# A change to a kernel

A Trainium2 kernel in Tile. Each change is traced through the code before it is run; then its result is given, and at the end why.

## The inputs

From the reference program:

~~~python
kernel_name = 'mk_adaln_d2_jaxref_r8_7e34f6'
~~~

The reference program's inputs, by name, type and shape:

~~~text
L0_attn_x: float32 [8, 256, 128]
L0_attn_W_qkv: float32 [128, 384]
L0_attn_b_qkv: float32 [384]
L0_attn_W_out: float32 [128, 128]
L0_attn_b_out: float32 [128]
L0_ffn_Wfc_s: float32 [128, 512]
L0_ffn_bfc_s: float32 [512]
L0_ffn_Wproj_s: float32 [512, 128]
L0_ffn_bproj_s: float32 [128]
L0_ffn_Wr: float32 [128, 8]
L0_ffn_Wfc: float32 [8, 128, 512]
L0_ffn_bfc: float32 [8, 512]
L0_ffn_Wproj: float32 [8, 512, 128]
L0_ffn_bproj: float32 [8, 128]
L0_c: float32 [8, 128]
L0_wmod: float32 [128, 768]
L1_attn_w_q: float32 [16, 64, 128]
L1_attn_w_k: float32 [16, 64, 128]
L1_attn_w_v: float32 [16, 64, 128]
L1_attn_w_o: float32 [128, 1024]
L1_ffn_gate_w: float32 [128, 16]
L1_ffn_gate_b: float32 [16]
L1_ffn_shared_wg: float32 [128, 64]
L1_ffn_shared_wu: float32 [128, 64]
L1_ffn_shared_wd: float32 [64, 128]
L1_ffn_experts_wg: float32 [16, 128, 64]
L1_ffn_experts_wu: float32 [16, 128, 64]
L1_ffn_experts_wd: float32 [16, 64, 128]
L1_c: float32 [8, 128]
L1_wmod: float32 [128, 768]
~~~

## The kernel

This version passes the check below. Parts that the changes do not touch are left out, as marked.

~~~python
import math
from contextlib import ExitStack
import concourse.bass as bass
import concourse.tile as tile
from concourse import mybir
from concourse.masks import make_causal_mask, make_identity
from concourse._compat import with_exitstack
F32 = mybir.dt.float32
BF16 = mybir.dt.bfloat16
AF = mybir.ActivationFunctionType
ALU = mybir.AluOpType
AX = mybir.AxisListType
P = 128
B, S = 8, 256
NT = B * S
TW = 512
NW = NT // TW
NTT = NT // P
H = 16
NG = H // 4
D0, D1 = 8, 64
E0, FC = 8, 4
E1, I1 = 16, 64
EPS = 1e-5
MASKED = -1e30
R_MIN, R_MAX = 1e-30, 1e20
@with_exitstack
def general_path(ctx: ExitStack, tc: tile.TileContext, i: dict, out: bass.AP):
    nc = tc.nc
    const = ctx.enter_context(tc.tile_pool(name="const", bufs=1))
    w1p = ctx.enter_context(tc.tile_pool(name="w1", bufs=1))
    xp = ctx.enter_context(tc.tile_pool(name="x", bufs=1))
    lnp = ctx.enter_context(tc.tile_pool(name="ln", bufs=2))
    small = ctx.enter_context(tc.tile_pool(name="small", bufs=4))
    ps = ctx.enter_context(tc.tile_pool(name="ps", bufs=1, space=bass.MemoryType.PSUM))
    def ps_a(shape, name):
        return ps.tile(shape, F32, tag="a", bufs=3, name=name)
    def ps_b(shape, name):
        return ps.tile(shape, F32, tag="b", bufs=2, name=name)
    def ps_c(shape, name):
        return ps.tile(shape, F32, tag="c", bufs=1, name=name)
    def ps_d(shape, name):
        return ps.tile(shape, F32, tag="d", bufs=2, name=name)
    turn = [0]
    def evacuate(dst, src):
        turn[0] += 1
        if turn[0] % 2:
            nc.vector.tensor_copy(dst, src)
        else:
            nc.scalar.copy(dst, src)
    def load(pool, name, eng):
        t = pool.tile(list(i[name].shape), F32, tag=name, name=name)
        eng.dma_start(out=t, in_=i[name])
        return t
    cT = [load(const, f"c{n}", nc.sync) for n in range(2)]
    x = []
    for w in range(NW):
        xw = xp.tile([P, TW], F32, tag=f"x{w}", name=f"x{w}")
        nc.sync.dma_start(out=xw, in_=i["x"][:, bass.ts(w, TW)])
        x.append(xw)
    h = [xp.tile([P, TW], F32, tag=f"h{w}", name=f"h{w}") for w in range(NW)]
    kb = [xp.tile([P, H * S], F32, tag=f"kb{n}", name=f"kb{n}") for n in range(2)]
    l0 = ExitStack()
    w0p = l0.enter_context(tc.tile_pool(name="w0", bufs=1))
# ... lines 65 to 69 left out
    ident = const.tile([P, P], F32, name="ident")
    make_identity(nc, ident)
    identb = const.tile([P, P], BF16, name="identb")
    nc.vector.tensor_copy(identb, ident)
    maskb = const.tile([P, P], BF16, name="maskb")
    make_causal_mask(nc, maskb, MASKED)
    eps = const.tile([P, 1], F32, name="eps")
    nc.vector.memset(eps, EPS)
    hm = const.tile([P, H], F32, name="hm")
    nc.gpsimd.memset(hm, 1.0)
    for base, cm, step in ((0, 1, -D0), (D0 - 1, -1, D0)):
        nc.gpsimd.affine_select(
            out=hm, in_=hm, compare_op=ALU.is_ge, fill=0.0, base=base,
            pattern=[[step, H]], channel_multiplier=cm,
        )
    rank = const.tile([P, E1], F32, name="rank")
# ... lines 86 to 88 left out
    wfc = w0p.tile([P, 1 + E0, FC * P], F32, name="wfc")
    wproj = w0p.tile([P, 1 + E0, FC, P], F32, name="wproj")
# ... lines 91 to 98 left out
    gate_b = w1p.tile([P, E1], F32, name="gate_b")
    nc.sync.dma_start(out=gate_b, in_=i["gate_b"].partition_broadcast(P))
    def modulation(n):
        sc = small.tile([P, B], F32, tag="sc", name=f"sc{n}")
        nc.scalar.activation(sc, cT[n], AF.Silu)
        mp = ps_c([P, 6, B], f"mp{n}")
        for k in range(6):
            nc.tensor.matmul(out=mp[:, k, :], lhsT=wmod[n][:, bass.ts(k, P)], rhs=sc, start=True, stop=True)
        md = const.tile([P, 6, B], F32, tag=f"md{n}", name=f"md{n}")
        nc.vector.tensor_copy(md, mp)
        for k in (1, 4):
            nc.vector.tensor_scalar_add(md[:, k, :], md[:, k, :], 1.0)
        for k in (2, 5):
            neg = small.tile([P, B], F32, tag="neg", name=f"neg{n}{k}")
            sign = small.tile([P, B], F32, tag="sign", name=f"sign{n}{k}")
            g = md[:, k, :]
            nc.vector.tensor_scalar(neg, g, -1.0, None, ALU.mult)
            nc.vector.tensor_scalar(sign, g, 0.0, 2.0, ALU.is_ge, ALU.mult)
            nc.vector.tensor_tensor(neg, neg, g, ALU.max)
            nc.vector.tensor_scalar(neg, neg, 0.25, None, ALU.max)
            nc.vector.scalar_tensor_tensor(g, sign, -1.0, neg, ALU.add, ALU.mult)
        return md
    md = [modulation(n) for n in range(2)]
    def layernorm(w, m, ks, kc, tag):
        nt = TW // P
        xt = ps_b([P, nt, P], f"xt{tag}")
        for j in range(nt):
            nc.tensor.transpose(xt[:, j, :], x[w][:, bass.ts(j, P)], ident)
        st = small.tile([P, nt, 6], F32, tag="st", name=f"st{tag}")
        mv = small.tile([P, nt, 2], F32, tag="mv", name=f"mv{tag}")
        for j in range(nt):
            nc.vector.bn_stats(st[:, j, :], xt[:, j, :])
            nc.vector.bn_aggr(mv[:, j, :], st[:, j, :])
        rstd = small.tile([P, nt, 1], F32, tag="rstd", name=f"rstd{tag}")
        nc.scalar.activation(rstd, mv[:, :, 1:2], AF.Sqrt, bias=eps)
        nc.vector.reciprocal(rstd, rstd)
        xn = lnp.tile([P, nt, P], F32, tag="xn", name=f"xn{tag}")
        for j in range(nt):
            nc.vector.tensor_scalar(xn[:, j, :], xt[:, j, :], mv[:, j, 0:1], rstd[:, j, :], ALU.subtract, ALU.mult)
        nt_ps = ps_b([P, TW], f"nt{tag}")
        for j in range(nt):
            nc.tensor.transpose(nt_ps[:, bass.ts(j, P)], xn[:, j, :], ident)
        for j in range(TW // S):
            b = w * (TW // S) + j
            c = bass.ts(j, S)
            nc.vector.tensor_scalar(
                h[w][:, c], nt_ps[:, c], m[:, kc, b : b + 1], m[:, ks, b : b + 1], ALU.mult, ALU.add
            )
    def batch_cols(tiles, b):
        return tiles[b * S // TW][:, bass.ds(b * S % TW, S)]
    def attention(pool, dh, project, scores, finish, layer):
        state = {}
        def stage_scores(b, g, part):
            if part == 0:
                state["sums", b, g] = small.tile([P, 8], F32, tag="sums", name=f"sums{layer}_{b}_{g}")
# ... lines 154 to 159 left out
            nm = small.tile([P, nh], F32, tag="nm", name=f"nm{tag}")
            nc.vector.tensor_reduce(nm, sc, AX.X, ALU.max, negate=True)
            pe = pool.tile([P, nh, nk], F32, tag="pe", bufs=3, name=f"pe{tag}")
# ... lines 163 to 169 left out
        def stage_transpose(b, g, part):
            tag = f"{layer}_{b}_{g}_{part}"
            pe = state.pop(("pe", b, g, part)).rearrange("p a k -> p (a k)")
            tp = ps_b([P, 4, P], f"tp{tag}")
            for j in range(4):
                nc.tensor.transpose(tp[:, j, :], pe[:, bass.ts(j, P)], ident)
            pt = pool.tile([P, 4, P], F32, tag="pt", bufs=3, name=f"pt{tag}")
            evacuate(pt, tp)
            state["pt", b, g, part] = pt
        def stage_values(b, g, part):
            pt = state.pop(("pt", b, g, part))
            v = state["v", b]
            if part == 0:
                state["o", b, g] = ps_c([P, 2, 4, dh], f"o{layer}_{b}_{g}")
                if g == 0:
                    state["osb", b] = pool.tile([P, 2, H, dh], F32, tag="osb", bufs=2, name=f"osb{layer}_{b}")
# ... lines 186 to 200 left out
            if part == 2:
                rs = small.tile([P, 2, 4, 1], F32, tag="rs", name=f"rs{layer}_{b}_{g}")
                sums = state.pop(("sums", b, g))
                nc.vector.reciprocal(rs.rearrange("p a k o -> p (a k o)"), sums)
                nc.vector.tensor_tensor(
                    state["osb", b][:, :, 4 * g : 4 * g + 4, :], state.pop(("o", b, g)),
                    rs.to_broadcast([P, 2, 4, dh]), ALU.mult,
                )
                if g == NG - 1:
                    finish(b, state.pop(("osb", b)))
        units = [(b, g, part) for b in range(B) for g in range(NG) for part in range(3)]
        state["v", 0] = project(0)
        for n in range(len(units) + 2):
            if n < len(units):
                b, g, part = units[n]
                stage_scores(b, g, part)
                if (g, part) == (1, 0) and b + 1 < B:
                    state["v", b + 1] = project(b + 1)
            if 1 <= n <= len(units):
                stage_transpose(*units[n - 1])
            if n >= 2:
                stage_values(*units[n - 2])
    def add_mask(sc, cols):
        n = sc.shape[1]
        nc.tensor.matmul(
            out=sc[:, :, cols], lhsT=identb, rhs=maskb.unsqueeze(1).to_broadcast([P, n, P]),
            start=False, stop=True,
        )
    def top2_weights(pool, p, ne, tag):
        shape = [P, NTT, ne]
        rk = rank[:, E1 - ne :].unsqueeze(1).to_broadcast(shape)
        work = pool.tile(shape, F32, tag="tw", name=f"tw{tag}")
        eq = pool.tile(shape, F32, tag="teq", name=f"teq{tag}")
        sel = pool.tile(shape, F32, tag="tsel", name=f"tsel{tag}")
        best = [pool.tile([P, NTT, 1], F32, tag=f"tb{k}", name=f"tb{k}{tag}") for k in range(2)]
        top = pool.tile([P, NTT, 1], F32, tag="ttop", name=f"ttop{tag}")
# ... lines 237 to 252 left out
    def router_logits(wr, ne, tag):
        lg = ps_c([P, NTT, ne], f"lg{tag}")
        for j in range(NTT):
            w, c = divmod(j * P, TW)
            nc.tensor.matmul(out=lg[:, j, :], lhsT=h[w][:, bass.ds(c, P)], rhs=wr, start=True, stop=True)
        return lg
    def gate_rows(pool, gates, tag):
        nt, ne = gates.shape[1], gates.shape[2]
        gm = pool.tile([P, nt, ne, P // ne], F32, tag="gm", bufs=2, name=f"gm{tag}")
        nc.gpsimd.tensor_copy(gm, gates.unsqueeze(3).to_broadcast([P, nt, ne, P // ne]))
        gp = ps_b([P, nt, P], f"gp{tag}")
        for j in range(nt):
            nc.tensor.transpose(gp[:, j, :], gm[:, j].rearrange("p a m -> p (a m)"), ident)
        return gp.rearrange("p a m -> p (a m)")
    for w in range(NW):
        layernorm(w, md[0], 0, 1, f"0a{w}")
    with tc.tile_pool(name="at0", bufs=2) as ap0:
        qT, kbd = {}, {}
        def project0(b):
            hb = batch_cols(h, b)
            qk = ps_d([P, 2, S], f"qk0_{b}")
            for k in range(2):
                nc.tensor.matmul(out=qk[:, k, :], lhsT=wqkv[:, bass.ts(k, P)], rhs=hb, start=True, stop=True)
            q = ap0.tile([P, S], F32, tag="q", name=f"q0_{b}")
            nc.vector.tensor_scalar(q, qk[:, 0, :], bqkv[:, 0:1], 1.0 / math.sqrt(D0), ALU.add, ALU.mult)
            k = ap0.tile([P, S], F32, tag="k", name=f"k0_{b}")
            nc.vector.tensor_scalar(k, qk[:, 1, :], bqkv[:, 1:2], None, ALU.add)
            kd = kb[b % 2].rearrange("p (n t) -> p n t", n=H)
            for n in range(H):
                nc.gpsimd.tensor_scalar(kd[:, n, :], k, hm[:, n : n + 1], 1.0, ALU.mult, ALU.mult)
            vp = ps_d([P, 2, P], f"vp0_{b}")
            for j in range(2):
                nc.tensor.matmul(
                    out=vp[:, j, :], lhsT=hb[:, bass.ts(j, P)], rhs=wqkv[:, bass.ts(2, P)], start=True, stop=True
                )
            v = ap0.tile([P, 2, P], F32, tag="v", name=f"v0_{b}")
            nc.vector.tensor_copy(v, vp)
            qT[b], kbd[b] = q, kd
            return v
        def scores0(sc, b, head, part):
            nh, nk = sc.shape[1], sc.shape[2]
            nc.tensor.matmul(
                out=sc, lhsT=qT[b][:, bass.ts(min(part, 1), P)], rhs=kbd[b][:, head : head + nh, 0:nk],
                start=True, stop=False,
            )
            add_mask(sc, bass.ds(nk - P, P))
        def finish0(b, osb):
            tp = ps_b([P, 2, P], f"ot0_{b}")
            for j in range(2):
                nc.tensor.transpose(tp[:, j, :], osb[:, j].rearrange("p n d -> p (n d)"), ident)
            aT = ap0.tile([P, S], F32, tag="aT", name=f"aT0_{b}")
            nc.vector.tensor_scalar(aT, tp.rearrange("p j t -> p (j t)"), bqkv[:, 2:3], None, ALU.add)
            y = ps_d([P, S], f"y0_{b}")
            nc.tensor.matmul(out=y, lhsT=wout, rhs=aT, start=True, stop=True)
            t = ap0.tile([P, S], F32, tag="t", name=f"t0_{b}")
            nc.vector.tensor_scalar(t, y, bout, md[0][:, 2, b : b + 1], ALU.add, ALU.mult)
            xb = batch_cols(x, b)
            nc.vector.tensor_tensor(xb, xb, t, ALU.add)
# ... lines 311 to 313 left out
    for w in range(NW):
        layernorm(w, md[0], 3, 4, f"0b{w}")
    with tc.tile_pool(name="ff0", bufs=2) as fp0, tc.tile_pool(name="rt0", bufs=1) as rp0:
        lg = router_logits(l0_wr, E0, "0")
        shape = [P, NTT, E0]
        pr = rp0.tile(shape, F32, name="pr0")
        red = rp0.tile([P, NTT, 1], F32, name="red0")
# ... lines 321 to 328 left out
        def ffn0_hidden(w, e):
            gb = None
            if e:
                gp = gate_rows(fp0, gates0[:, bass.ts(w, TW // P), e - 1 : e], f"0_{w}_{e}")
                gb = fp0.tile([P, TW], F32, tag="gb", name=f"gb0_{w}_{e}")
                nc.vector.tensor_copy(gb, gp)
            hs = fp0.tile([P, FC, TW], F32, tag="hs", name=f"hs0_{w}_{e}")
            for c in range(FC):
                hp = ps_a([P, TW], f"hp0_{w}_{e}_{c}")
                nc.tensor.matmul(out=hp, lhsT=wfc[:, e, bass.ts(c, P)], rhs=h[w], start=True, stop=True)
                nc.scalar.activation(hs[:, c, :], hp, AF.Gelu_apprx_tanh, bias=bfc[:, e, c : c + 1])
            return hs, gb
        def ffn0_project(w, e, hs, gb):
# ... lines 342 to 344 left out
            if e == 0:
                accs[w] = fp0.tile([P, TW], F32, tag="acc", name=f"acc0_{w}")
                nc.vector.tensor_scalar(accs[w], y, bproj[:, 0:1], None, ALU.add)
            else:
                t = fp0.tile([P, TW], F32, tag="t", name=f"tf0_{w}_{e}")
                nc.vector.scalar_tensor_tensor(t, y, bproj[:, e : e + 1], gb, ALU.add, ALU.mult)
                nc.vector.tensor_tensor(accs[w], accs[w], t, ALU.add)
            if e == E0:
                for j in range(TW // S):
# ... lines 354 to 357 left out
                    )
        jobs = [(w, e) for w in range(NW) for e in range(1 + E0)]
        ready = None
        for n in range(len(jobs) + 1):
            done, ready = ready, ffn0_hidden(*jobs[n]) if n < len(jobs) else None
            if n:
                ffn0_project(*jobs[n - 1], *done)
    l0.close()
    for w in range(NW):
        layernorm(w, md[1], 0, 1, f"1a{w}")
    NC1 = H // 2
    with tc.tile_pool(name="at1", bufs=2) as ap1:
        qT1 = {}
        kd1 = [k.rearrange("p (c n t) -> p c n t", c=NC1, n=2) for k in kb]
        def project1(b):
            hb = batch_cols(h, b)
            q = ap1.tile([P, NC1, S], F32, tag="q", name=f"q1_{b}")
            kd = kd1[b % 2]
            v = ap1.tile([P, 2, H * D1], F32, tag="v", name=f"v1_{b}")
            for c in range(0, NC1, 2):
                qp = ps_d([P, 2, S], f"qp1_{b}_{c}")
                for k in range(2):
                    nc.tensor.matmul(
                        out=qp[:, k, :], lhsT=w1["wq1"][:, bass.ts(c + k, P)], rhs=hb, start=True, stop=True
                    )
                nc.scalar.mul(q[:, c : c + 2, :], qp, 1.0 / math.sqrt(D1))
                kp = ps_d([P, 2, S], f"kp1_{b}_{c}")
                for k in range(2):
                    nc.tensor.matmul(
                        out=kp[:, k, :], lhsT=w1["wk1"][:, bass.ts(c + k, P)], rhs=hb, start=True, stop=True
                    )
                for k in range(2):
                    r = slice(k * D1, (k + 1) * D1)
                    evacuate(kd[r, c : c + 2, k, :], kp[r])
            for j in range(2):
                for k in range(2):
                    vp = ps_d([P, 512], f"vp1_{b}_{j}_{k}")
                    nc.tensor.matmul(
                        out=vp, lhsT=hb[:, bass.ts(j, P)], rhs=w1["wv1"][:, bass.ts(k, 512)], start=True, stop=True
                    )
                    evacuate(v[:, j, bass.ts(k, 512)], vp)
            qT1[b] = q
            return v
        def scores1(sc, b, head, part):
            nk = sc.shape[2]
            for k in range(sc.shape[1] // 2):
                c = head // 2 + k
                pair = sc[:, 2 * k : 2 * k + 2, :]
                nc.tensor.matmul(
                    out=pair, lhsT=qT1[b][:, c, bass.ts(min(part, 1), P)], rhs=kd1[b % 2][:, c, :, 0:nk],
                    start=True, stop=False,
                )
                add_mask(pair, bass.ds(nk - P, P))
        def finish1(b, osb):
            aT = ap1.tile([P, NC1, S], F32, tag="aT", name=f"aT1_{b}")
            for c in range(0, NC1, 2):
                tp = ps_b([P, 2, S], f"ot1_{b}_{c}")
                for k in range(2):
                    for j in range(2):
                        src = osb[:, j, 2 * (c + k) : 2 * (c + k) + 2, :].rearrange("p n d -> p (n d)")
                        nc.tensor.transpose(tp[:, k, bass.ts(j, P)], src, ident)
                evacuate(aT[:, c : c + 2, :], tp)
            y = ps_d([P, S], f"y1_{b}")
            for c in range(NC1):
                nc.tensor.matmul(out=y, lhsT=w1["wo1"][:, c, :], rhs=aT[:, c, :], start=(c == 0), stop=(c == NC1 - 1))
            xb = batch_cols(x, b)
            nc.vector.scalar_tensor_tensor(xb, y, md[1][:, 2, b : b + 1], xb, ALU.mult, ALU.add)
        attention(ap1, D1, project1, scores1, finish1, 1)
    for w in range(NW):
        layernorm(w, md[1], 3, 4, f"1b{w}")
    with tc.tile_pool(name="ff1", bufs=3) as fp1, tc.tile_pool(name="rt1", bufs=1) as rp1:
        lg = router_logits(w1["gate_w"], E1, "1")
        pr = rp1.tile([P, NTT, E1], F32, name="pr1")
# ... lines 431 to 433 left out
        NP = E1 // 2
        outs = {}
        def ffn1_hidden(w, p):
# ... lines 437 to 442 left out
            a = fp1.tile([m, TW], F32, tag="a", name=f"a1_{w}_{p}")
# ... lines 444 to 449 left out
        def ffn1_project(w, p, a):
# ... lines 451 to 454 left out
            if p == NP:
                t = fp1.tile([P, TW], F32, tag="t", name=f"tf1_{w}")
# ... lines 457 to 463 left out
                nc.sync.dma_start(out=out[:, bass.ts(w, TW)], in_=x[w])
        jobs = [(w, p) for w in range(NW) for p in range(NP + 1)]
        ready = None
        for n in range(len(jobs) + 1):
            done, ready = ready, ffn1_hidden(*jobs[n]) if n < len(jobs) else None
            if n:
                ffn1_project(*jobs[n - 1], done)
@with_exitstack
def fast_path(ctx: ExitStack, tc: tile.TileContext, i: dict, out: bass.AP, bad: bass.AP):
    nc = tc.nc
    const = ctx.enter_context(tc.tile_pool(name="const", bufs=1))
    w1p = ctx.enter_context(tc.tile_pool(name="w1", bufs=1))
    xp = ctx.enter_context(tc.tile_pool(name="x", bufs=1))
    lnp = ctx.enter_context(tc.tile_pool(name="ln", bufs=2))
    small = ctx.enter_context(tc.tile_pool(name="small", bufs=4))
    ps_scope = ExitStack()
    psp = {}
    def psum(name):
        psp["ps"] = ps_scope.enter_context(tc.tile_pool(name=f"ps{name}", bufs=1, space=bass.MemoryType.PSUM))
    psum("a")
    def ps_a(shape, name):
        return psp["ps"].tile(shape, F32, tag="a", bufs=3, name=name)
    def ps_b(shape, name):
        return psp["ps"].tile(shape, F32, tag="b", bufs=2, name=name)
    def ps_c(shape, name):
        return psp["ps"].tile(shape, F32, tag="c", bufs=1, name=name)
    def ps_d(shape, name):
        return psp["ps"].tile(shape, F32, tag="d", bufs=2, name=name)
    turn = [0]
    def evacuate(dst, src):
        turn[0] += 1
        if turn[0] % 2:
            nc.vector.tensor_copy(dst, src)
        else:
            nc.scalar.copy(dst, src)
    def load(pool, name, eng):
        t = pool.tile(list(i[name].shape), F32, tag=name, name=name)
        eng.dma_start(out=t, in_=i[name])
        return t
    cT = [load(const, f"c{n}", nc.sync) for n in range(2)]
    x = []
    for w in range(NW):
        xw = xp.tile([P, TW], F32, tag=f"x{w}", name=f"x{w}")
        nc.sync.dma_start(out=xw, in_=i["x"][:, bass.ts(w, TW)])
        x.append(xw)
    h = [xp.tile([P, TW], F32, tag=f"h{w}", name=f"h{w}") for w in range(NW)]
    sums = [xp.tile([P, B, S], F32, tag=f"sums{n}", name=f"sums{n}") for n in range(2)]
    good = [xp.tile([P, B * S], F32, tag=f"good{n}", name=f"good{n}") for n in range(2)]
    l0 = ExitStack()
    w0p = l0.enter_context(tc.tile_pool(name="w0", bufs=1))
# ... lines 514 to 516 left out
    wout = load(w0p, "wout", nc.gpsimd)
    bout = load(w0p, "bout", nc.gpsimd)
    ident = const.tile([P, P], F32, name="ident")
    make_identity(nc, ident)
    eps = const.tile([P, 1], F32, name="eps")
    nc.vector.memset(eps, EPS)
    hm = const.tile([P, H], F32, name="hm")
    nc.gpsimd.memset(hm, 1.0)
    for base, cm, step in ((0, 1, -D0), (D0 - 1, -1, D0)):
        nc.gpsimd.affine_select(
            out=hm, in_=hm, compare_op=ALU.is_ge, fill=0.0, base=base,
            pattern=[[step, H]], channel_multiplier=cm,
        )
    rank = const.tile([P, E1], F32, name="rank")
    for e in range(E1):
        nc.vector.memset(rank[:, e : e + 1], float(E1 - e))
    l0_wr = load(w0p, "wr", nc.sync)
    wfc = w0p.tile([P, 1 + E0, FC * P], F32, name="wfc")
    wproj = w0p.tile([P, 1 + E0, FC, P], F32, name="wproj")
    bfc = load(w0p, "bfc", nc.sync)
    bproj = load(w0p, "bproj", nc.sync)
    for n in range(0, 1 + E0, 3):
        nc.sync.dma_start(out=wfc[:, n : n + 3], in_=i["wfc"][:, n : n + 3])
        nc.sync.dma_start(out=wproj[:, n : n + 3], in_=i["wproj"][:, n : n + 3])
    w1 = {}
    for n in ("wq1", "wk1", "wv1", "wo1", "gate_w", "wg1", "wu1", "wd1", "wds1"):
        w1[n] = load(w1p, n, nc.sync)
    gate_b = w1p.tile([P, E1], F32, name="gate_b")
    nc.sync.dma_start(out=gate_b, in_=i["gate_b"].partition_broadcast(P))
    def modulation(n):
        sc = small.tile([P, B], F32, tag="sc", name=f"sc{n}")
        nc.scalar.activation(sc, cT[n], AF.Silu)
        mp = ps_c([P, 6, B], f"mp{n}")
        for k in range(6):
            nc.tensor.matmul(out=mp[:, k, :], lhsT=wmod[n][:, bass.ts(k, P)], rhs=sc, start=True, stop=True)
        md = const.tile([P, 6, B], F32, tag=f"md{n}", name=f"md{n}")
        nc.vector.tensor_copy(md, mp)
        for k in (1, 4):
            nc.vector.tensor_scalar_add(md[:, k, :], md[:, k, :], 1.0)
        for k in (2, 5):
            neg = small.tile([P, B], F32, tag="neg", name=f"neg{n}{k}")
            sign = small.tile([P, B], F32, tag="sign", name=f"sign{n}{k}")
            g = md[:, k, :]
            nc.vector.tensor_scalar(neg, g, -1.0, None, ALU.mult)
            nc.vector.tensor_scalar(sign, g, 0.0, 2.0, ALU.is_ge, ALU.mult)
            nc.vector.tensor_tensor(neg, neg, g, ALU.max)
            nc.vector.tensor_scalar(neg, neg, 0.25, None, ALU.max)
            nc.vector.scalar_tensor_tensor(g, sign, -1.0, neg, ALU.add, ALU.mult)
        return md
    md = [modulation(n) for n in range(2)]
    def layernorm(w, m, ks, kc, tag, ps_=None):
        ps_ = ps_ or ps_b
        nt = TW // P
        xt = ps_([P, nt, P], f"xt{tag}")
        for j in range(nt):
            nc.tensor.transpose(xt[:, j, :], x[w][:, bass.ts(j, P)], ident)
        st = small.tile([P, nt, 6], F32, tag="st", name=f"st{tag}")
        mv = small.tile([P, nt, 2], F32, tag="mv", name=f"mv{tag}")
        for j in range(nt):
            nc.vector.bn_stats(st[:, j, :], xt[:, j, :])
            nc.vector.bn_aggr(mv[:, j, :], st[:, j, :])
        rstd = small.tile([P, nt, 1], F32, tag="rstd", name=f"rstd{tag}")
        nc.scalar.activation(rstd, mv[:, :, 1:2], AF.Sqrt, bias=eps)
        nc.vector.reciprocal(rstd, rstd)
        xn = lnp.tile([P, nt, P], F32, tag="xn", name=f"xn{tag}")
        for j in range(nt):
            nc.vector.tensor_scalar(xn[:, j, :], xt[:, j, :], mv[:, j, 0:1], rstd[:, j, :], ALU.subtract, ALU.mult)
        nt_ps = ps_([P, TW], f"nt{tag}")
        for j in range(nt):
            nc.tensor.transpose(nt_ps[:, bass.ts(j, P)], xn[:, j, :], ident)
        for j in range(TW // S):
            b = w * (TW // S) + j
            c = bass.ts(j, S)
            nc.vector.tensor_scalar(
                h[w][:, c], nt_ps[:, c], m[:, kc, b : b + 1], m[:, ks, b : b + 1], ALU.mult, ALU.add
            )
    def batch_cols(tiles, b):
        return tiles[b * S // TW][:, bass.ds(b * S % TW, S)]
    def judge(n):
        r = sums[n].rearrange("p b q -> p (b q)")
        nc.gpsimd.tensor_scalar(good[n], r, R_MIN, 1.0, ALU.is_ge, ALU.mult)
        nc.gpsimd.tensor_scalar(r, r, R_MAX, 1.0, ALU.is_le, ALU.mult)
        nc.gpsimd.tensor_tensor(good[n], good[n], r, ALU.mult)
    def causal(pt):
        nc.gpsimd.affine_select(
            out=pt, in_=pt, compare_op=ALU.is_ge, fill=0.0, base=0,
            pattern=[[0, pt.shape[1]], [1, P]], channel_multiplier=-1,
        )
    def pipelined(units, scores, values, lag, also):
        for n in range(len(units) + lag):
            if n < len(units):
                scores(*units[n])
                also(n)
            if n >= lag:
                values(*units[n - lag])
    def top2_weights(pool, p, ne, tag):
        shape = [P, NTT, ne]
        rk = rank[:, E1 - ne :].unsqueeze(1).to_broadcast(shape)
        work = pool.tile(shape, F32, tag="tw", name=f"tw{tag}")
        eq = pool.tile(shape, F32, tag="teq", name=f"teq{tag}")
        sel = pool.tile(shape, F32, tag="tsel", name=f"tsel{tag}")
        best = [pool.tile([P, NTT, 1], F32, tag=f"tb{k}", name=f"tb{k}{tag}") for k in range(2)]
        top = pool.tile([P, NTT, 1], F32, tag="ttop", name=f"ttop{tag}")
        for k in range(2):
            src = p if k == 0 else work
            nc.vector.tensor_reduce(best[k], src, AX.X, ALU.max)
            nc.vector.tensor_tensor(eq, src, best[k].to_broadcast(shape), ALU.is_equal)
            nc.vector.tensor_tensor(eq, eq, rk, ALU.mult)
            nc.vector.tensor_reduce(top, eq, AX.X, ALU.max)
            dst = sel if k == 0 else eq
            nc.vector.tensor_tensor(dst, rk, top.to_broadcast(shape), ALU.is_equal)
            if k == 0:
                nc.vector.scalar_tensor_tensor(work, sel, -4.0, p, ALU.mult, ALU.add)
        nc.vector.tensor_tensor(sel, sel, eq, ALU.add)
        nc.vector.tensor_tensor(top, best[0], best[1], ALU.add)
        nc.vector.reciprocal(top, top)
        nc.vector.tensor_tensor(sel, sel, p, ALU.mult)
        nc.vector.tensor_tensor(sel, sel, top.to_broadcast(shape), ALU.mult)
        return sel
    def router_logits(wr, ne, tag):
        lg = ps_c([P, NTT, ne], f"lg{tag}")
        for j in range(NTT):
            w, c = divmod(j * P, TW)
            nc.tensor.matmul(out=lg[:, j, :], lhsT=h[w][:, bass.ds(c, P)], rhs=wr, start=True, stop=True)
        return lg
    def gate_rows(pool, gates, tag):
        nt, ne = gates.shape[1], gates.shape[2]
        gm = pool.tile([P, nt, ne, P // ne], F32, tag="gm", bufs=2, name=f"gm{tag}")
        nc.gpsimd.tensor_copy(gm, gates.unsqueeze(3).to_broadcast([P, nt, ne, P // ne]))
        gp = ps_b([P, nt, P], f"gp{tag}")
        for j in range(nt):
            nc.tensor.transpose(gp[:, j, :], gm[:, j].rearrange("p a m -> p (a m)"), ident)
        return gp.rearrange("p a m -> p (a m)")
    layernorm(0, md[0], 0, 1, "0a0")
    ps_scope.close()
    with (
        tc.tile_pool(name="at0", bufs=2) as ap0,
        tc.tile_pool(name="ps0", bufs=2, space=bass.MemoryType.PSUM) as pp,
    ):
        jm = ap0.tile([P, 4], F32, bufs=1, name="jm")
        nc.vector.tensor_reduce(jm, hm.rearrange("p (g j) -> p j g", j=4), AX.X, ALU.add)
        oh = ap0.tile([P, 4, 32], F32, bufs=1, name="oh")
        nc.vector.memset(oh, 0.0)
        vm = [ap0.tile([P, 2, H, 32], F32, tag=f"vm{n}", bufs=1, name=f"vm{n}") for n in range(3)]
# ... lines 661 to 664 left out
        bv = ap0.tile([P, P], F32, bufs=1, name="bv")
        nc.sync.dma_start(out=bv, in_=i["bv"].partition_broadcast(P))
        st0 = {}
        def project0(b):
            hb = batch_cols(h, b)
            qk = pp.tile([P, 2, S], F32, tag="p", name=f"qk0_{b}")
            for k in range(2):
                nc.tensor.matmul(out=qk[:, k, :], lhsT=wqkv[:, bass.ts(k, P)], rhs=hb, start=True, stop=True)
            q = ap0.tile([P, S], F32, tag="q", name=f"q0_{b}")
            nc.vector.tensor_scalar(q, qk[:, 0, :], bqkv[:, 0:1], 1.0 / math.sqrt(D0), ALU.add, ALU.mult)
            k = ap0.tile([P, S], F32, tag="k", name=f"k0_{b}")
            nc.vector.tensor_scalar(k, qk[:, 1, :], bqkv[:, 1:2], None, ALU.add)
            qm = ap0.tile([P, 4, S], F32, tag="qm", name=f"qm0_{b}")
            for j in range(4):
                nc.gpsimd.tensor_scalar(qm[:, j, :], q, jm[:, j : j + 1], 1.0, ALU.mult, ALU.mult)
            vp = pp.tile([P, 2, P], F32, tag="p", name=f"vp0_{b}")
            for j in range(2):
                nc.tensor.matmul(
                    out=vp[:, j, :], lhsT=hb[:, bass.ts(j, P)], rhs=wqkv[:, bass.ts(2, P)], start=True, stop=True
                )
            v = vm[b % 3].rearrange("p k (g j) m -> p (k g) j m", j=4)
            vs = vp.rearrange("p k (g j d) -> p (k g) j d", j=4, d=D0)
            bs = bv.rearrange("p (g j d) -> p g j d", j=4, d=D0)
            for j in range(4):
                for n in range(2):
                    nc.vector.tensor_tensor(
                        v[:, bass.ts(n, 4), j, bass.ts(j, D0)], vs[:, bass.ts(n, 4), j, :], bs[:, :, j, :], ALU.add
                    )
            st0["qkv", b] = qm, k, vm[b % 3]
        def scores0(b, u):
            qm, k, v = st0["qkv", b]
            pt = ap0.tile([P, 4, 512], F32, tag="pt", bufs=4, name=f"pt0_{b}_{u}")
            cols = bass.ts(u // 2, P)
            for half in range(2):
                sc = pp.tile([P, 2, 512], F32, tag="s", name=f"sc0_{b}_{u}_{half}")
                for n in range(2):
                    r = bass.ts(2 * half + n, 32)
                    rhs = qm[r, bass.ts(u, 2), :] if u < 2 else qm[r, :, P:]
                    nc.tensor.matmul(
                        out=sc[:, n, :].rearrange("p (a q) -> p a q", q=rhs.shape[2]), lhsT=k[r, cols], rhs=rhs,
                        start=True, stop=True,
                    )
                nc.scalar.activation(pt[:, bass.ts(half, 2), :], sc, AF.Exp)
                w = pt[:, bass.ts(half, 2), :].rearrange("p g q -> p (g q)")
                if u < 2:
                    causal(w.rearrange("p (a q) -> p a q", q=S)[:, :, 0:P])
                else:
                    causal(w.rearrange("p (a q) -> p a q", q=P))
            st0["pt", b, u] = pt
        def values0(b, u):
            v = st0["qkv", b][2]
            pt = st0.pop(("pt", b, u))
            if u == 0:
                st0["o", b] = pp.tile([P, 2, S], F32, tag="o", name=f"o0_{b}")
            o = st0["o", b]
            for what in range(2):
                for n in range(2 if u < 2 else 4):
                    j = 2 * u + n if u < 2 else n
                    for g in range(4):
                        lhsT = v[:, u // 2, 4 * g + j, :] if what == 0 else oh[:, j, :]
                        q = bass.ds(0, S) if u < 2 else bass.ds(P, P)
                        rhs = pt[:, g, bass.ts(n, S if u < 2 else P)]
                        nc.tensor.matmul(
                            out=o[bass.ts(g, 32), what, q], lhsT=lhsT, rhs=rhs,
                            start=(u == 0 and what == 0 and n == 0), stop=(u == 2 and n == 3),
                            skip_group_check=True,
                        )
            if u == 2:
                normalise0(b, st0.pop(("o", b)))
        def normalise0(b, o):
            r = sums[0][:, b, :]
            nc.vector.reciprocal(r, o[:, 1, :])
            aT = ap0.tile([P, S], F32, tag="aT", name=f"aT0_{b}")
            nc.vector.tensor_tensor(aT, o[:, 0, :], r, ALU.mult)
            st0["aT", b] = aT
        def finish0(b):
            aT = st0.pop(("aT", b))
            y = pp.tile([P, S], F32, tag="p", name=f"y0_{b}")
            nc.tensor.matmul(out=y, lhsT=wout, rhs=aT, start=True, stop=True)
            t = ap0.tile([P, S], F32, tag="t", name=f"t0_{b}")
            nc.vector.tensor_scalar(t, y, bout, md[0][:, 2, b : b + 1], ALU.add, ALU.mult)
            xb = batch_cols(x, b)
            nc.vector.tensor_tensor(xb, xb, t, ALU.add)
        def ps_ln(shape, name):
            return pp.tile(shape, F32, tag="p", name=name)
        def also0(n):
            b, u = divmod(n, 3)
            if u == 0 and b + 1 < B:
                project0(b + 1)
            if u == 1 and b % 2 == 0 and b + 2 < B:
                layernorm(b // 2 + 1, md[0], 0, 1, f"0a{b // 2 + 1}", ps_ln)
            if u == 2 and b:
                finish0(b - 1)
                if b % 2 == 0:
                    layernorm(b // 2 - 1, md[0], 3, 4, f"0b{b // 2 - 1}", ps_ln)
        project0(0)
        pipelined([(b, u) for b in range(B) for u in range(3)], scores0, values0, 2, also0)
        finish0(B - 1)
        layernorm(NW - 1, md[0], 3, 4, f"0b{NW - 1}", ps_ln)
    psum("b")
    with tc.tile_pool(name="ff0", bufs=2) as fp0, tc.tile_pool(name="rt0", bufs=1) as rp0:
        lg = router_logits(l0_wr, E0, "0")
        shape = [P, NTT, E0]
        pr = rp0.tile(shape, F32, name="pr0")
        red = rp0.tile([P, NTT, 1], F32, name="red0")
        nc.vector.tensor_reduce(red, lg, AX.X, ALU.max)
        nc.vector.tensor_tensor(pr, lg, red.to_broadcast(shape), ALU.subtract)
        nc.scalar.activation(pr, pr, AF.Exp)
        nc.vector.tensor_reduce(red, pr, AX.X, ALU.add)
        nc.vector.reciprocal(red, red)
        nc.vector.tensor_tensor(pr, pr, red.to_broadcast(shape), ALU.mult)
        gates0 = top2_weights(rp0, pr, E0, "0")
        accs = {}
        def ffn0_hidden(w, e):
            gb = None
            if e:
                gp = gate_rows(fp0, gates0[:, bass.ts(w, TW // P), e - 1 : e], f"0_{w}_{e}")
                gb = fp0.tile([P, TW], F32, tag="gb", name=f"gb0_{w}_{e}")
                nc.vector.tensor_copy(gb, gp)
            hs = fp0.tile([P, FC, TW], F32, tag="hs", name=f"hs0_{w}_{e}")
            for c in range(FC):
                hp = ps_a([P, TW], f"hp0_{w}_{e}_{c}")
                nc.tensor.matmul(out=hp, lhsT=wfc[:, e, bass.ts(c, P)], rhs=h[w], start=True, stop=True)
                nc.scalar.activation(hs[:, c, :], hp, AF.Gelu_apprx_tanh, bias=bfc[:, e, c : c + 1])
            return hs, gb
        def ffn0_project(w, e, hs, gb):
            y = ps_d([P, TW], f"yf0_{w}_{e}")
            for c in range(FC):
                nc.tensor.matmul(out=y, lhsT=wproj[:, e, c, :], rhs=hs[:, c, :], start=(c == 0), stop=(c == FC - 1))
            if e == 0:
                accs[w] = fp0.tile([P, TW], F32, tag="acc", name=f"acc0_{w}")
                nc.vector.tensor_scalar(accs[w], y, bproj[:, 0:1], None, ALU.add)
            else:
                t = fp0.tile([P, TW], F32, tag="t", name=f"tf0_{w}_{e}")
                nc.vector.scalar_tensor_tensor(t, y, bproj[:, e : e + 1], gb, ALU.add, ALU.mult)
                nc.vector.tensor_tensor(accs[w], accs[w], t, ALU.add)
            if e == E0:
                for j in range(TW // S):
                    b = w * (TW // S) + j
                    xb = batch_cols(x, b)
                    nc.vector.scalar_tensor_tensor(
                        xb, accs[w][:, bass.ts(j, S)], md[0][:, 5, b : b + 1], xb, ALU.mult, ALU.add
                    )
        jobs = [(w, e) for w in range(NW) for e in range(1 + E0)]
        ready = None
        for n in range(len(jobs) + 1):
            done, ready = ready, ffn0_hidden(*jobs[n]) if n < len(jobs) else None
            if n:
                ffn0_project(*jobs[n - 1], *done)
            if n == 2:
                judge(0)
            if n < len(jobs) and jobs[n][0] and jobs[n][1] == 1:
                w = jobs[n][0] - 1
                layernorm(w, md[1], 0, 1, f"1a{w}")
    layernorm(NW - 1, md[1], 0, 1, f"1a{NW - 1}")
    l0.close()
    ps_scope.close()
    NC1 = H // 2
    with (
        tc.tile_pool(name="at1", bufs=2) as ap1,
        tc.tile_pool(name="rd1", bufs=2, space=bass.MemoryType.DRAM) as dp1,
        tc.tile_pool(name="ps1", bufs=2, space=bass.MemoryType.PSUM) as pp,
    ):
        on = ap1.tile([P, 4, 32], F32, bufs=1, name="on")
        nc.vector.memset(on, 0.0)
        for n in range(4):
            nc.vector.memset(on[:, n, bass.ts(n, 8)], 1.0)
        st1 = {}
        def project1(b, part):
            hb = batch_cols(h, b)
            if part == 0:
                st1["q", b] = ap1.tile([P, NC1, S], F32, tag="q", name=f"q1_{b}")
                st1["k", b] = ap1.tile([P, NC1, S], F32, tag="k", name=f"k1_{b}")
                st1["v", b] = ap1.tile([P, 2, H * D1], F32, tag="v", name=f"v1_{b}")
            c = bass.ts(part, 2)
            for what in ("q", "k"):
                ps_ = pp.tile([P, 2, S], F32, tag="p", name=f"{what}p1_{b}_{part}")
                for n in range(2):
                    nc.tensor.matmul(
                        out=ps_[:, n, :], lhsT=w1[f"w{what}1"][:, bass.ts(2 * part + n, P)], rhs=hb,
                        start=True, stop=True,
                    )
                evacuate(st1[what, b][:, c, :], ps_)
            j, k = divmod(part, 2)
            vp = pp.tile([P, 512], F32, tag="p", name=f"vp1_{b}_{part}")
            nc.tensor.matmul(
                out=vp, lhsT=hb[:, bass.ts(j, P)], rhs=w1["wv1"][:, bass.ts(k, 512)], start=True, stop=True
            )
            evacuate(st1["v", b][:, j, bass.ts(k, 512)], vp)
        blocks = ((0, slice(0, S), slice(0, S)), (1, slice(S, 384), slice(P, S)))
        def scores1(b, u):
            q, k = st1["q", b], st1["k", b]
            for c in (2 * u, 2 * u + 1):
                sc = pp.tile([P, 2, 512], F32, tag="s", name=f"sc1_{b}_{c}")
                pt = ap1.tile([P, 2, 384], F32, tag="pt", bufs=4, name=f"pt1_{b}_{c}")
                for kb, cols, qs in blocks:
                    for n in range(2):
                        r = bass.ts(n, D1)
                        nc.tensor.matmul(
                            out=sc[:, n, cols], lhsT=k[r, c, bass.ts(kb, P)], rhs=q[r, c, qs], start=True, stop=True
                        )
                nc.scalar.activation(pt, sc[:, :, 0:384], AF.Exp, scale=1.0 / math.sqrt(D1))
                for n in range(2):
                    w = pt[:, n, :].rearrange("p (a q) -> p a q", q=P)
                    causal(w[:, 0:3:2, :])
                st1["pt", b, c] = pt
        def values1(b, u):
            v = st1["v", b]
            if u == 0:
                st1["s", b] = pp.tile([P, S], F32, tag="sum", bufs=1, name=f"sum1_{b}")
                st1["ou", b] = ap1.tile([P, NC1, S], F32, tag="ou", name=f"ou1_{b}")
            s = st1["s", b]
            o = pp.tile([P, 2, S], F32, tag="o", bufs=1, name=f"o1_{b}_{u}")
            pts = [st1.pop(("pt", b, 2 * u + m)) for m in range(2)]
            for m in range(2):
                for kb, cols, qs in blocks:
# ... lines 881 to 885 left out
            for kb, cols, qs in blocks:
                for m in range(2):
                    for n in range(2):
                        nc.tensor.matmul(
                            out=s[bass.ts(2 * m + n, 32), qs], lhsT=on[:, u, :], rhs=pts[m][:, n, cols],
                            start=(kb == 0 and u == 0), stop=(kb == 1 and u == 3), skip_group_check=True,
                        )
            evacuate(st1["ou", b][:, bass.ts(u, 2), :], o)
            if u == 3:
                r = sums[1][:, b, :]
                nc.vector.reciprocal(r, s)
                if b == B - 1:
                    return
                rd = dp1.tile([4, 4, S], F32, tag="rd", name=f"rd1_{b}")
                for m in range(4):
                    nc.sync.dma_start(out=rd[m], in_=r[32 * m : 32 * m + 32 : 8, :])
                rb = ap1.tile([P, NC1, S], F32, tag="rb", name=f"rb1_{b}")
                for n in range(2):
                    for e in range(2):
                        nc.sync.dma_start(
                            out=rb[bass.ts(n, D1), e::2, :], in_=rd[2 * e + n].partition_broadcast(D1)
                        )
                st1["rb", b] = rb
        def finish1(b):
            aT = st1.pop(("ou", b))
            nc.vector.tensor_tensor(aT, aT, st1.pop(("rb", b)), ALU.mult)
            y = pp.tile([P, S], F32, tag="p", name=f"y1_{b}")
            for c in range(NC1):
                nc.tensor.matmul(out=y, lhsT=w1["wo1"][:, c, :], rhs=aT[:, c, :], start=(c == 0), stop=(c == NC1 - 1))
            xb = batch_cols(x, b)
            nc.vector.scalar_tensor_tensor(xb, y, md[1][:, 2, b : b + 1], xb, ALU.mult, ALU.add)
        sel = ap1.tile([P, 4, 2, 2, D1], F32, bufs=1, name="sel")
        nc.gpsimd.memset(sel, 0.0)
        nc.gpsimd.affine_select(
            out=sel, in_=sel, compare_op=ALU.not_equal, fill=1.0, base=0,
            pattern=[[-8, 4], [-64, 2], [-32, 2], [0, D1]], channel_multiplier=1,
        )
        def finish1_last(b):
            aT = st1.pop(("ou", b))
            for u in range(4):
                rp = pp.tile([P, 2, S], F32, tag="p", name=f"rp1_{u}")
                for m in range(2):
                    nc.tensor.matmul(
                        out=rp[:, m, :], lhsT=sel[:, u, m].rearrange("p n d -> p (n d)"), rhs=sums[1][:, b, :],
                        start=True, stop=True,
                    )
                nc.vector.tensor_tensor(aT[:, bass.ts(u, 2), :], aT[:, bass.ts(u, 2), :], rp, ALU.mult)
            y = pp.tile([P, S], F32, tag="o", bufs=1, name="y1_last")
            for c in range(NC1):
                nc.tensor.matmul(out=y, lhsT=w1["wo1"][:, c, :], rhs=aT[:, c, :], start=(c == 0), stop=(c == NC1 - 1))
            xb = batch_cols(x, b)
            nc.vector.scalar_tensor_tensor(xb, y, md[1][:, 2, b : b + 1], xb, ALU.mult, ALU.add)
        def ps_ln(shape, name):
            return pp.tile(shape, F32, tag="p", name=name)
        def also1(n):
            b, u = divmod(n, 4)
            if b + 1 < B:
                project1(b + 1, u)
            if u == 2 and b:
                finish1(b - 1)
            if u == 3 and b and b % 2 == 0:
                layernorm(b // 2 - 1, md[1], 3, 4, f"1b{b // 2 - 1}", ps_ln)
        for part in range(4):
            project1(0, part)
        pipelined([(b, u) for b in range(B) for u in range(4)], scores1, values1, 1, also1)
        finish1_last(B - 1)
        layernorm(NW - 1, md[1], 3, 4, f"1b{NW - 1}", ps_ln)
    psum("c")
    with tc.tile_pool(name="ff1", bufs=3) as fp1, tc.tile_pool(name="rt1", bufs=1) as rp1:
        lg = router_logits(w1["gate_w"], E1, "1")
        pr = rp1.tile([P, NTT, E1], F32, name="pr1")
        nc.vector.tensor_tensor(pr, lg, gate_b.unsqueeze(1).to_broadcast([P, NTT, E1]), ALU.add)
        nc.scalar.activation(pr, pr, AF.Sigmoid)
        gates1 = top2_weights(rp1, pr, E1, "1")
        NP = E1 // 2
        outs = {}
        def ffn1_hidden(w, p):
            m = P if p < NP else I1
            cols = bass.ds(p * P, m)
            g = ps_a([m, TW], f"g1_{w}_{p}")
            nc.tensor.matmul(out=g, lhsT=w1["wg1"][:, cols], rhs=h[w], start=True, stop=True)
            u = ps_d([m, TW], f"u1_{w}_{p}")
            nc.tensor.matmul(out=u, lhsT=w1["wu1"][:, cols], rhs=h[w], start=True, stop=True)
            a = fp1.tile([m, TW], F32, tag="a", name=f"a1_{w}_{p}")
            nc.scalar.activation(a, g, AF.Silu)
            nc.vector.tensor_tensor(a, a, u, ALU.mult)
            if p < NP:
                gp = gate_rows(fp1, gates1[:, bass.ts(w, TW // P), 2 * p : 2 * p + 2], f"1_{w}_{p}")
                nc.vector.tensor_tensor(a, a, gp, ALU.mult)
            return a
        def ffn1_project(w, p, a):
            if p == 0:
                outs[w] = ps_c([P, TW], f"of1_{w}")
            wd = w1["wd1"][:, p, :] if p < NP else w1["wds1"]
            nc.tensor.matmul(out=outs[w], lhsT=wd, rhs=a, start=(p == 0), stop=(p == NP))
            if p == NP:
                t = fp1.tile([P, TW], F32, tag="t", name=f"tf1_{w}")
                nc.vector.tensor_tensor(t, h[w], outs[w], ALU.add)
                for j in range(TW // S):
                    b = w * (TW // S) + j
                    xb = batch_cols(x, b)
                    nc.vector.scalar_tensor_tensor(
                        xb, t[:, bass.ts(j, S)], md[1][:, 5, b : b + 1], xb, ALU.mult, ALU.add
                    )
                nc.sync.dma_start(out=out[:, bass.ts(w, TW)], in_=x[w])
        jobs = [(w, p) for w in range(NW) for p in range(NP + 1)]
        ready = None
        for n in range(len(jobs) + 1):
            done, ready = ready, ffn1_hidden(*jobs[n]) if n < len(jobs) else None
            if n:
                ffn1_project(*jobs[n - 1], done)
            if n == 2:
                judge(1)
    red = small.tile([P, 1], F32, tag="red", bufs=1, name="good_red")
    nc.gpsimd.tensor_tensor(good[0], good[0], good[1], ALU.mult)
    nc.vector.tensor_reduce(red, good[0], AX.X, ALU.min)
    ones = small.tile([P, 1], F32, tag="ones", bufs=1, name="good_ones")
# ... lines 1003 to 1007 left out
def adaln_two_layers(tc: tile.TileContext, i: dict, out: bass.AP):
    nc = tc.nc
    with tc.tile_pool(name="flag", bufs=1) as fp:
        bad = fp.tile([1, 1], mybir.dt.int32, name="bad")
        with tc.manual_schedule(engines={mybir.EngineType.PE}):
            fast_path(tc, i, out, bad)
        redo = nc.values_load(bad[0:1, 0:1], min_val=0, max_val=1, skip_runtime_bounds_check_because="a comparison")
        with tc.If(redo > 0):
            general_path(tc, i, out)
def _laid_out(a):
    import numpy as np
    def chunks(m):
        return m.reshape(-1, P, m.shape[1]).transpose(1, 0, 2)
    def with_shared(shared, experts):
        return np.concatenate([shared[None], experts], axis=0)
    wfc = with_shared(a["L0_ffn_Wfc_s"], a["L0_ffn_Wfc"])
    wproj = with_shared(a["L0_ffn_Wproj_s"], a["L0_ffn_Wproj"])
# ... lines 1025 to 1055 left out
def kernel(**inputs):
# ... lines 1057 to 1061 left out
    args = {
        k: nc.dram_tensor(f"in_{k}_dram", v.shape, mybir.dt.from_np(v.dtype), kind="ExternalInput").ap()
        for k, v in laid.items()
    }
    out = nc.dram_tensor("out_0_dram", (P, NT), F32, kind="ExternalOutput").ap()
    with tile.TileContext(nc) as tc:
        adaln_two_layers(tc, args, out)
    r = _run(nc, [{f"in_{k}_dram": v for k, v in laid.items()}], core_ids=[0])
    return _np.ascontiguousarray(r.results[0]["out_0_dram"].T).reshape(B, S, P)
~~~

## The check

Each version is built for the chip and then run in the instruction-level simulator with its race detector on. The run must end, and the outputs must be finite and agree with the reference within bounds. A version can fail by a data race, a semaphore race, a deadlock, NaN or inf, wrong values, a read of memory that it has not written, or a refusal by the build. The simulator fills memory that was never written with NaN and refuses most reads of bytes that still belong to an earlier tile. Tile gives a tile its slot at its first write; tiles of one tag take their slots in the order in which the code first writes them, while other ready work may be reordered; a deadlock over slots is found when the kernel is built.

## Change 1, to the kernel above

~~~diff
--- before.py
+++ after.py
@@ -564,8 +564,17 @@
             nc.vector.scalar_tensor_tensor(g, sign, -1.0, neg, ALU.add, ALU.mult)
         return md
     md = [modulation(n) for n in range(2)]
-    def layernorm(w, m, ks, kc, tag, ps_=None):
+    def layernorm(*args):
+        for step in layernorm_steps(*args):
+            step()
+    def layernorm_steps(w, m, ks, kc, tag, ps_=None):
         ps_ = ps_ or ps_b
+        xn = []
+        return (
+            lambda: xn.append(normalise(w, tag, ps_)),
+            lambda: modulate(w, m, ks, kc, tag, ps_, xn[0]),
+        )
+    def normalise(w, tag, ps_):
         nt = TW // P
         xt = ps_([P, nt, P], f"xt{tag}")
         for j in range(nt):
@@ -581,6 +590,9 @@
         xn = lnp.tile([P, nt, P], F32, tag="xn", name=f"xn{tag}")
         for j in range(nt):
             nc.vector.tensor_scalar(xn[:, j, :], xt[:, j, :], mv[:, j, 0:1], rstd[:, j, :], ALU.subtract, ALU.mult)
+        return xn
+    def modulate(w, m, ks, kc, tag, ps_, xn):
+        nt = TW // P
         nt_ps = ps_([P, TW], f"nt{tag}")
         for j in range(nt):
             nc.tensor.transpose(nt_ps[:, bass.ts(j, P)], xn[:, j, :], ident)
@@ -749,14 +761,17 @@
             return pp.tile(shape, F32, tag="p", name=name)
         def also0(n):
             b, u = divmod(n, 3)
+            if st0["ln"]:
+                st0["ln"].pop(0)()
             if u == 0 and b + 1 < B:
                 project0(b + 1)
             if u == 1 and b % 2 == 0 and b + 2 < B:
-                layernorm(b // 2 + 1, md[0], 0, 1, f"0a{b // 2 + 1}", ps_ln)
+                st0["ln"] += layernorm_steps(b // 2 + 1, md[0], 0, 1, f"0a{b // 2 + 1}", ps_ln)
             if u == 2 and b:
                 finish0(b - 1)
                 if b % 2 == 0:
-                    layernorm(b // 2 - 1, md[0], 3, 4, f"0b{b // 2 - 1}", ps_ln)
+                    st0["ln"] += layernorm_steps(b // 2 - 1, md[0], 3, 4, f"0b{b // 2 - 1}", ps_ln)
+        st0["ln"] = []
         project0(0)
         pipelined([(b, u) for b in range(B) for u in range(3)], scores0, values0, 2, also0)
         finish0(B - 1)
@@ -815,7 +830,10 @@
                 judge(0)
             if n < len(jobs) and jobs[n][0] and jobs[n][1] == 1:
                 w = jobs[n][0] - 1
-                layernorm(w, md[1], 0, 1, f"1a{w}")
+                steps = layernorm_steps(w, md[1], 0, 1, f"1a{w}")
+                steps[0]()
+            if n < len(jobs) and jobs[n][0] and jobs[n][1] == 2:
+                steps[1]()
     layernorm(NW - 1, md[1], 0, 1, f"1a{NW - 1}")
     l0.close()
     ps_scope.close()
@@ -941,10 +959,13 @@
             b, u = divmod(n, 4)
             if b + 1 < B:
                 project1(b + 1, u)
+            if st1["ln"]:
+                st1["ln"].pop(0)()
             if u == 2 and b:
                 finish1(b - 1)
-            if u == 3 and b and b % 2 == 0:
-                layernorm(b // 2 - 1, md[1], 3, 4, f"1b{b // 2 - 1}", ps_ln)
+                if b % 2 == 0:
+                    st1["ln"] += layernorm_steps(b // 2 - 1, md[1], 3, 4, f"1b{b // 2 - 1}", ps_ln)
+        st1["ln"] = []
         for part in range(4):
             project1(0, part)
         pipelined([(b, u) for b in range(B) for u in range(4)], scores1, values1, 1, also1)
~~~

### Trace

1. The hunks in order.
 - Hunk 1 (fast_path): `layernorm` becomes a runner over `layernorm_steps`, which returns two lambdas, `normalise` and `modulate`. Tags are unchanged: "xt"/"nt" through `ps_`, `st`, `mv`, `rstd` in `small` (4), `xn` in `lnp` (2).
 - Hunk 2: `normalise` ends with `return xn`; `modulate` starts, with its own `nt = TW // P`.
 - Hunk 3 (`also0`): a list `st0["ln"]`, one step popped at the head of each call; both layernorms are queued. PSUM tag "p", 2 slots.
 - Hunk 4 (ffn0 loop): `steps[0]()` at e=1, `steps[1]()` at e=2. PSUM tag "b", 2 slots.
 - Hunk 5 (`also1`): one step popped after `project1`; queueing moves from u=3 to u=2, after `finish1`. Tag "p" of the ps1 pool.

2. Hunk 1, binding. Do the lambdas see later values of loop variables? `lambda: xn.append(normalise(w, tag, ps_))` closes over parameters of one `layernorm_steps` call, and `xn = []` is made anew per call. Reassigning the outer `w` in the ffn0 loop does not reach them. `ps_ = ps_ or ps_b` precedes both lambdas, and the plain call `layernorm(0, md[0], 0, 1, "0a0")` passes five arguments, leaving `ps_=None`, so `ps_b` is taken. The second lambda reads `xn[0]`, filled by the first. The names `normalise` and `modulate` differ from `normalise0` and `modulation`. general_path has its own `layernorm` and is not touched.

3. Hunk 2, names. `normalise` uses `x`, `ident`, `eps`, `small`, `lnp`, all locals of fast_path bound before the first call. `modulate` needs `nt` for its transpose loop and binds it; `h` and `xn` are at hand. No operand, shape or engine changes in the split itself.

4. Hunk 3, first trips. Initially `st0["ln"] = []`, set before `pipelined` calls `also0`. n=0 (b=0,u=0): list empty, `project0(1)` reads h[0], written by 0a0. n=1 (0,1): queue 0a1, two steps. n=2 (0,2): pop normalise of x[1]. n=3 (1,0): pop modulate, h[1] written, and only then `project0(2)`, whose `batch_cols(h, 2)` is h[1] since 2*256//512 = 1. Does `project0(2)` read h[1] unwritten? The pop stands above the `if u == 0` line, so the write comes first in program order and Tile records the dependency.

5. Hunk 3, a middle trip, where two layernorms share the list. n=7 (2,1): queue 0a2. n=8 (2,2): pop normalise 0a2; `finish0(1)`; queue 0b0, leaving [mod 0a2, norm 0b0, mod 0b0]. n=9 (3,0): pop mod 0a2, h[2] ready, then `project0(4)` reads h[2]. n=10: norm 0b0 reads x[0]; batches 0 and 1 were added by `finish0(0)` at n=5 and `finish0(1)` at n=8. n=11: mod 0b0 overwrites h[0], last read by `project0(1)` at n=0. The queue order keeps 0a2 ahead of 0b0, so the backlog does not delay the needed one.

6. Hunk 3, the end. n=13 queues 0a3; n=14 normalises it and queues 0b1; n=15 modulates h[3] before `project0(6)`; n=16 and 17 run 0b1, whose x[1] got `finish0(2)` at n=11 and `finish0(3)` at n=14. b=6: `b + 2 < B` is false; n=20 runs `finish0(5)` and queues 0b2; n=21 and 22 run it. n=23 finds the list empty and does `finish0(6)`. After the loop come `finish0(7)` and 0b3. Is any step left in the list when at0 and ps0 close? None: three 0a and three 0b layernorms are queued, and twelve steps are popped, at n=2,3,8,9,10,11,14,15,16,17,21,22.

7. Slots of "p" and `xn` in layer 0, with PE kept in code order. `xt` takes a "p" slot at its first transpose; it is freed after the four DVE `tensor_scalar` that write `xn`. Could PE wait for something behind it? At n=8 PE order is `scores0(2, 2)`, xt transposes, then `y0_1`, then `values0(2, 0)`, then at n=9 `scores0(3, 0)` and the nt transposes. Freeing xt needs bn_stats, Sqrt, reciprocal, tensor_scalar: DVE and ACT only, none fed by a later matmul. `y0_1` is freed by DVE likewise. The longest new hold is of `xn`, in SBUF, from one step to the next, at most one outstanding because a modulate always follows its normalise as the next pop; two slots suffice. `xn` first writes wait at most on earlier PE transposes. No cycle forms.

8. PE neighbours. The transposes now stand between `scores0` and `project0`. `scores0` uses 32-row tiles (`k[r, cols]`), and the Trainium skill warns in its PSUM page that different row tiles must not access one bank at once. The "p" tiles are 4*128*4 = 2048 bytes, one whole bank, and the "s" tiles are [2,512] fp32, two banks, each n filling its own bank. A transpose therefore never shares a bank with a live sc tile, and the reuse of a "p" bank passes through a reader's release.

9. Hunk 4. For w=1: n=9 is (1,0), which projects (0,8) and adds into x[0] through `if e == E0`. n=10 is (1,1): steps[0] reads x[0], after that write. n=11 is (1,2): steps[1] writes h[0]. The last reader of h[0] is `ffn0_hidden(0, 8)` at n=8, and the router logits are earlier still. Is `steps` bound at e==2? Both conditions ask a nonzero window, and (w,1) precedes (w,2). The final window uses n=28 and 29 for x[2]; the loop runs to n=36, so nothing is lost. n=36 is guarded by `n < len(jobs)`. The plain layernorm of window 3 follows the last projection.

10. Slots of "b" in ffn0. Order: gp(w,1), xt, gp(w,2), nt, gp(w,3). gp is freed by `tensor_copy(gb, gp)`, xt by the DVE normalise, nt by the h writes. gb has two slots, released by `ffn0_project`; gb(w,2) needs gb(w,0), which does not exist, or gb of an earlier projected job. No wait points at later PE work. `ffn0_project`'s body is printed in this path.

11. Hunk 5. n=10 (2,2): `finish1(1)`, queue 1b0. n=11 (2,3): `project1(3,3)`, then normalise x[0], which has `finish1(0)` (n=6) and `finish1(1)`. n=12 (3,0): `project1(4,0)` reads h[2], then mod writes h[0], last read by `project1(1,3)` at n=3. b=4: n=18 queues 1b1, run at 19 and 20; h[1] was last read by `project1(3,3)` at n=11. b=6: n=26 queues 1b2, run at 27 and 28; x[2] has `finish1(4)` (n=22) and `finish1(5)` (n=26), and h[2] was last read by `project1(5,3)` at n=19. The list is empty at n=31; 1b3 follows `finish1_last`. `st1["ln"]` is a string key beside tuple keys and is set before `pipelined`.

12. Tag "p" in ps1: q and k projections, vp, xt or nt, y1, and the rp tiles of `finish1_last`. y1 waits on the `rb` DMA through aT, but that DMA depends on `values1` of batch b-1, issued before on PE (batch 1 u=3 at n=8, before n=10). xt at n=11 waits at worst for an earlier "p" evacuation. Part of `values1` is left out; it is not altered and the argument does not use those lines. The PSUM total is unchanged at 2+4+1+1 = 8 banks.

13. Weighing. The change delays work by one or two units without altering arithmetic. The riskiest new access is `project0(b + 1)` reading h right after the delayed modulate; `st0["ln"].pop(0)()` above `if u == 0` closes it, and the backlog at n=8 leaves the needed step at the list's head. No fault was found; a pass is forecast.

Verdict before the run: it passes the check (chance of passing: 95 in 100).

### Result

The version passed the check. It also gave the right result on a Trainium2 chip.

## Why change 1 passed

A near version read memory that it had not written, or went out of bounds:

~~~text
RuntimeError: Attempt to read data for sbuf tensor h1_92 (id: 14) accessed memory that's uninitialized
~~~

From that version to this one:

~~~diff
--- before.py
+++ after.py
@@ -762,8 +762,8 @@
         def also0(n):
             b, u = divmod(n, 3)
+            if st0["ln"]:
+                st0["ln"].pop(0)()
             if u == 0 and b + 1 < B:
                 project0(b + 1)
-            if st0["ln"]:
-                st0["ln"].pop(0)()
             if u == 1 and b % 2 == 0 and b + 2 < B:
                 st0["ln"] += layernorm_steps(b // 2 + 1, md[0], 0, 1, f"0a{b // 2 + 1}", ps_ln)
~~~

The riskiest place is `also0` at n=3, where (b, u) = (1, 0). The layernorm `0a1` is queued at n=1, normalised at n=2 and writes `h[1]` only in `modulate`, popped at n=3. In the same call `project0(2)` reads `batch_cols(h, 2)`, which is `h[1]` because 2*256//512 = 1. The line `st0["ln"].pop(0)()` stands above `if u == 0 and b + 1 < B:`, so the write precedes the read in code order. Tile then derives the dependency from that order.

The near version differs only in that pop standing after `project0(b + 1)`. There, `project0(2)` reads `h[1]` while no instruction has written it yet, and a later write cannot order an earlier read. The message names `h1_92` as uninitialized, and `h[1]` is made with `name=f"h{w}"`; the reading instruction is not named, but `project0(2)` is the first in code order to read that tile.

The same position holds at n=9 (`project0(4)`, `h[2]`) and n=15 (`project0(6)`, `h[3]`). At n=8 the pop takes `0a2`'s normalise and the `+=` puts `0b0` at the tail, so `0a2`'s modulate, queued at n=7, heads the list. The deciding rule, write before read in code order, follows from the code and the message. The chip result was also right.

The trace in hindsight. Step 4 decided it: it asked whether `project0(2)` reads `h[1]` unwritten and closed that with the pop above `if u == 0`, the very lines the near version swaps. Steps 5 and 6 recount correctly, twelve pops included.

Step 13 is false in "delays work by one or two units": `0b0` used to run at n=8 and now normalises at n=10 and modulates at n=11, a delay of up to three; in the ffn0 loop and layer 1 normalise is not delayed at all and modulate by one. The conclusion does not depend on it.

The pass settles the slot doubts of steps 7, 10 and 12 for this build. Step 12 touches the partly omitted `values1` but does not rest on the missing lines.

To carry over. When work that produces a tile is split into queued steps run from a loop callback, find the trip where the last step writes the tile and check that its pop stands above the first read in that same trip, including trips where another job is queued behind it.
